# A change to a kernel

A Trainium2 kernel in raw Bass for eight cores. Each change is traced through the code before it is run; then its result is given, and at the end why.

## The inputs

From the reference program:

~~~python
kernel_name = 'mk_adj_seq_d4_adj_r2_3fea8d'
~~~

The reference program's inputs, by name, type and shape, before any split over the cores:

~~~text
x: float32 [8, 1024, 256]
adj: int32 [8, 1024, 1024]
L0_gnn_ln1_g: float32 [256]
L0_gnn_ln1_b: float32 [256]
L0_gnn_ln2_g: float32 [256]
L0_gnn_ln2_b: float32 [256]
L0_gnn_wq: float32 [256, 256]
L0_gnn_bq: float32 [256]
L0_gnn_wk: float32 [256, 256]
L0_gnn_bk: float32 [256]
L0_gnn_wv: float32 [256, 256]
L0_gnn_bv: float32 [256]
L0_gnn_wo: float32 [256, 256]
L0_gnn_bo: float32 [256]
L0_gnn_w1: float32 [256, 1024]
L0_gnn_b1: float32 [1024]
L0_gnn_w2: float32 [1024, 256]
L0_gnn_b2: float32 [256]
L1_gnn_W: float32 [512, 256]
L1_gnn_b: float32 [256]
L1_gnn_gamma: float32 [256]
L1_gnn_beta: float32 [256]
L2_gnn_Wq: float32 [256, 256]
L2_gnn_Wk: float32 [256, 256]
L2_gnn_Wv: float32 [256, 256]
L2_gnn_Wo: float32 [256, 256]
L2_gnn_bo: float32 [256]
L2_gnn_gamma: float32 [256]
L2_gnn_beta: float32 [256]
L3_gnn_Wq: float32 [2, 128, 256]
L3_gnn_bq: float32 [2, 128]
L3_gnn_Wk: float32 [2, 128, 256]
L3_gnn_bk: float32 [2, 128]
L3_gnn_Wc: float32 [2, 256, 256]
L3_gnn_ln_g: float32 [2, 256]
L3_gnn_ln_b: float32 [2, 256]
~~~

## The kernel

This version passes the check below. Parts that the changes do not touch are left out, as marked.

~~~python
import concourse.bass as bass
from concourse import mybir
from contextlib import ExitStack
F32 = mybir.dt.float32
F32R = mybir.dt.float32r
I32 = mybir.dt.int32
ALU = mybir.AluOpType
ACT = mybir.ActivationFunctionType
P = 128
D = 256
DC = D // P
BIG = 1.0e30
EPS = 1.0e-5
TURNED_BEFORE = 6
DV = D + 2
class Preload:
    def __init__(self, nc, ctx, N, w1, w2, w_fold, w_dir, gamma, beta, b1, b2):
        self.mask = ctx.enter_context(nc.sbuf_tensor("mask", [P, N // P, N], F32))
        flat = self.mask[:].rearrange("p t n -> p (t n)")
        self.places = [flat[:, i * DC * N:(i + 1) * DC * N] for i in range(4)]
        self.sources = (w1, w2, w_fold, w_dir)
        self.loaded = nc.alloc_semaphore(name="preloaded")
        self.rows = (gamma, beta, b1, b2)
        self.count = 16 * (3 + len(w_fold) + len(self.rows))
        self.col = ctx.enter_context(nc.sbuf_tensor("mlp_col", [P, 2, DC], F32))
        self.b1_col = ctx.enter_context(nc.sbuf_tensor("mlp_b1_col", [P, b1.shape[0] // P], F32))
        self.b2_row = ctx.enter_context(nc.sbuf_tensor("mlp_b2_row", [P, D], F32))
        self.w1, self.w2 = (place[:, 0:w.shape[0] // P * w.shape[1]].rearrange("p (c n) -> p c n", n=w.shape[1])
                            for place, w in zip(self.places, (w1, w2)))
        self.w_fold = [self.places[2][:, i * DC * D:(i + 1) * DC * D].rearrange("p (c n) -> p c n", n=D) for i in range(len(w_fold))]
        self.w_dir = self.places[3][:, 0:2 * DC * D].rearrange("p (j c n) -> p j c n", j=2, c=DC)
# ... lines 32 to 43 left out
class FirstNorm:
    def __init__(self, nc, ctx, x, z, tiles):
        def sb(name, shape):
            return ctx.enter_context(nc.sbuf_tensor(f"first_{name}", shape, F32))
        self.x, self.z, self.tiles = x, z, tiles
        self.stats, self.mean_var, self.c = sb("stats", [P, tiles, 6]), sb("mean_var", [P, tiles, 2]), sb("c", [P, 4, tiles])
        self.stats_part, self.stats_done, self.c_part, self.c_done, self.z_done = (
            nc.alloc_semaphore(name=f"first_{n}") for n in ("stats_part", "stats_done", "c_part", "c_done", "z_done"))
    def statistics(self, dve, t):
        dve.bn_stats(self.stats[:, t, :], self.x[:, t, :]).then_inc(self.stats_part, 1)
    def aggregate(self, dve):
        dve.wait_ge(self.stats_part, self.tiles)
        for t in range(self.tiles):
            dve.bn_aggr(self.mean_var[:, t, :], self.stats[:, t, :]).then_inc(self.stats_done, 1)
    def constants(self, pool, small):
        half, minus, eps = (small[:, k:k + 1].to_broadcast([P, self.tiles]) for k in range(3))
        pool.wait_ge(self.stats_done, self.tiles)
# ... lines 61 to 71 left out
class AttentionWeights:
    def __init__(self, nc, ctx, tag, wq, wk, wv, wo, bq, bk, bo, gamma, beta, score_scale, preload=None):
        def sb(name, shape, dt=F32):
            return ctx.enter_context(nc.sbuf_tensor(f"{tag}_{name}", shape, dt))
# ... lines 76 to 78 left out
        self.preload = preload
# ... lines 80 to 89 left out
        self.w_in, self.w_ps, self.w_part = (nc.alloc_semaphore(name=f"{tag}_{n}") for n in ("w_in", "w_ps", "w_part"))
# ... lines 91 to 93 left out
    def sync(self, sp):
        for raw, w in [] if self.preload else zip(self.raw, self.sources):
            sp.dma_start(raw[:], w.rearrange("(c p) n -> p c n", p=P)).then_inc(self.w_in, 16)
        sp.dma_start(self.gamma_row[:], self.gamma.partition_broadcast(P)).then_inc(self.w_in, 16)
        sp.dma_start(self.beta_row[:], self.beta.partition_broadcast(P)).then_inc(self.w_in, 16)
        if self.folded:
            sp.dma_start(self.bo_row[:], self.bo.partition_broadcast(P)).then_inc(self.w_in, 16)
        else:
            sp.dma_start(self.bqk[:, 0:1], self.bq.rearrange("(p o) -> p o", o=1)).then_inc(self.w_in, 16)
            sp.dma_start(self.bqk[:, 1:2], self.bk.rearrange("(p o) -> p o", o=1)).then_inc(self.w_in, 16)
    def fold(self, pe, j, m, banks):
# ... lines 105 to 109 left out
    def vector(self, dve, piece, banks=None):
        if piece == 0:
            dve.wait_ge(self.w_in, 16 * self.loads)
            if self.folded:
                for j in range(2):
                    dve.wait_ge(self.w_ps, j + 1)
                    dve.tensor_scalar(self.w_fold[j][:], banks[j][:].rearrange("p (c n) -> p c n", c=DC),
                                      self.score_scale if j == 0 else 1.0, None, ALU.mult).then_inc(self.w_part, 1)
            else:
                dve.tensor_scalar(self.raw[0][:], self.raw[0][:], self.score_scale, None, ALU.mult).then_inc(self.w_part, 1)
                dve.tensor_scalar(self.bqk[:, 0:1], self.bqk[:, 0:1], self.score_scale, None, ALU.mult).then_inc(self.w_part, 1)
        else:
            pairs = ([(self.w_fold[0], self.wq), (self.w_fold[1], self.wv)] if self.folded else
                     [(self.raw[0], self.wq), (self.raw[1], self.wk), (self.raw[2], self.wv)])
            full, (hi, lo) = pairs[piece - 1]
            dve.wait_ge(self.w_part, 2 * piece)
# ... lines 126 to 132 stand in the diff
    RING = 3
    QC = [DC if w.folded else 1 for w in weights]
    order = []
    for w, qc in zip(weights, QC):
# ... lines 137 to 143 stand in the diff
        return base[l] + max([i + 1 for i, f in enumerate(order[l]) if f[:len(kind)] == kind], default=0)
    def normed_by(g):
        return g // T * (T - 1) + min(g % T + 1, T - 1)
    with nc.cleanup_on_exit(), ExitStack() as ctx:
        def sb(name, shape, dt=F32):
            return ctx.enter_context(nc.sbuf_tensor(f"att_{name}", shape, dt))
        def pb(name, shape):
            return ctx.enter_context(nc.psum_tensor(f"att_{name}", shape, F32))
        def sem(name):
            return nc.alloc_semaphore(name=f"att_{name}")
# ... lines 154 to 157 left out
        kT = [(xT_hi, xT_lo) if w.folded else k_own for w in weights]
# ... lines 159 to 163 left out
        has_key = [sb(f"has_key{j}", [P, 1]) for j in range(2)]
        inv = sb("inv", [P, 2])
# ... lines 166 to 176 stand in the diff
        (proj_full, proj_hi, proj_lo, ones_made, score_full, bias_used, shifted, turned, exp_done, prob_high, prob_low_1,
         prob_low_2, out_full, out_read, has_key_made, inv_made, stats_part, stats_done, rstd_part, rstd_done, normed, new_part,
         new_done, res_biased, last_part, last_done) = (sem(n) for n in names.split())
        block = ctx.enter_context(nc.Block())
        xs = [x_in, x_other]
# ... lines 182 to 187 stand in the diff
            for t in range(T):
                if t < T - 1:
                    sp.wait_ge(new_done, normed_by(G - T + t))
                else:
                    sp.wait_ge(last_done, L)
                sp.dma_start(out_t[t], xs[L % 2][:, t, :]).then_inc(stored, 16)
            sp.wait_ge(stored, 16 * T)
        @block.gpsimd
        def _(pool):
# ... lines 197 to 216 left out
            def affine(g):
                l, t = divmod(g, T)
                w, new = weights[l], xs[(l + 1) % 2][:, t, :]
                pool.wait_ge(normed, normed_by(g))
# ... lines 221 to 226 stand in the diff
                    pool.tensor_tensor(xs[l % 2][:], xs[l % 2][:], w.bo_row[:].unsqueeze(1).to_broadcast([P, T, D]), ALU.add)\
                        .then_inc(res_biased, 1)
# ... lines 229 to 235 left out
        @block.scalar
        def _(act):
# ... lines 238 to 244 stand in the diff
                    dst, src = xT_hi[:, :, 2 * j * P:(2 * j + 2) * P], ps.rearrange("p (c n) -> p c n", c=DC)
                elif kind[0] == "Q":
                    dst, src, bias = qT_hi[:, kind[2], s], ps, 0.0 if w.folded else w.bqk[:, 0:1]
                elif kind[0] == "K":
                    dst, src, bias = kT[l][0][:, 0, s], ps, w.bqk[:, 1:2]
                else:
                    dst, src = v_hi[:, 2 * j:2 * j + 2, 0:D], ps.rearrange("p (t n) -> p t n", n=D)
                act.activation(dst, src, ACT.Identity, bias=bias).then_inc(proj_hi, 1)
            def exps(g):
                for h in range(2):
                    half = slice(h * T // 2, (h + 1) * T // 2)
                    act.wait_ge(turned, 2 * g + h + 1)
                    if g >= 2 and h == 0:
                        act.wait_ge(out_full, g - 1)
                    act.activation(prob[g % 2][:, half, :], ps_t[:, h * HALF:(h + 1) * HALF].rearrange("p (t n) -> p t n", n=P),
# ... lines 260 to 264 left out
            def normalise(g):
                l, t = divmod(g, T)
# ... lines 267 to 272 stand in the diff
                exps(l * T)
                end = (l + 1) * T
# ... lines 275 to 281 left out
        @block.tensor
        def _(pe):
            def three(out, l_hi, l_lo, r_hi, r_lo, n, last):
                pe.matmul(out, l_hi, r_hi, start=(n == 0), stop=False)
                pe.matmul(out, l_hi, r_lo, start=False, stop=False)
# ... lines 287 to 295 stand in the diff
                if kind[0] == "X":
                    if l > 0:
# ... lines 298 to 303 stand in the diff
                                              xs[l % 2][:, 2 * j + r, c * P:(c + 1) * P], ident[:])
# ... lines 305 to 310 stand in the diff
                            mm = three(ps[:, r * D:(r + 1) * D], xT_hi[:, c, ts], xT_lo[:, c, ts], w.wv[0][:, c, :],
                                       w.wv[1][:, c, :], c, DC - 1)
                else:
                    if not w.folded:
                        pe.wait_ge(w.w_part, w.steps)
                    if 4 * j + 2 >= TURNED_BEFORE or l > 0:
                        pe.wait_ge(proj_lo, place(l, ("X", 2 * j + 1)))
                    matrix = w.wq if kind[0] == "Q" else w.wk
# ... lines 319 to 322 left out
            def scores(g):
                l, t = divmod(g, T)
                if t == 0:
                    pe.wait_ge(proj_lo, max(place(l, kind) for kind in (("X",), ("K",), ("Q", 0))))
# ... lines 327 to 335 left out
            def turn(g):
                if g % T == 0:
                    pe.wait_ge(proj_lo, base[g // T + 1])
# ... lines 339 to 345 left out
            def weigh(g):
                if g == 0:
                    pe.wait_ge(ones_made, 3)
                else:
                    pe.wait_ge(out_read, g)
                for k in range(T):
                    if k == 0:
                        pe.wait_ge(prob_low_1, g + 1)
                    elif k == T // 2 or k == 3 * T // 4:
                        pe.wait_ge(prob_low_2, 2 * g + 4 * k // T - 1)
# ... lines 356 to 361 stand in the diff
                    fill(l, i)
                scores(first)
                fill(l, len(order[l]) - 1)
                scores(first + 1)
                turn(first)
                for g in range(first, end):
# ... lines 368 to 371 left out
                    if g >= end - EARLY and l + 1 < L:
                        fill(l + 1, g - end + EARLY)
# ... lines 374 to 379 stand in the diff
            inverses = 0
# ... lines 381 to 387 stand in the diff
                    s = slice(2 * j * P, (2 * j + 2) * P)
                    dst, src, hi = xT_lo[:, :, s], ps.rearrange("p (c n) -> p c n", c=DC), xT_hi[:, :, s]
                elif kind[0] == "Q":
                    dst, src, hi = qT_lo[:, kind[2], s], ps, qT_hi[:, kind[2], s]
                    bias = None if w.folded else w.bqk[:, 0:1]
                elif kind[0] == "K":
                    dst, src, hi, bias = kT[l][1][:, 0, s], ps, kT[l][0][:, 0, s], w.bqk[:, 1:2]
# ... lines 395 to 397 left out
                if bias is None:
                    dve.tensor_tensor(dst, src, hi.bitcast(F32), ALU.subtract).then_inc(proj_lo, 1)
                else:
                    dve.scalar_tensor_tensor(dst, src, bias, hi.bitcast(F32), ALU.add, ALU.subtract).then_inc(proj_lo, 1)
# ... lines 402 to 415 left out
            def finish(g):
                nonlocal inverses
                l, t = divmod(g, T)
                dve.wait_ge(out_full, g + 1)
                dve.reciprocal(inv[:, 0:1], ps_o[:, D:D + 1]).then_inc(inv_made, 1)
# ... lines 421 to 433 left out
                dve.scalar_tensor_tensor(y[g % 2][:], ps_o[:, 0:D], iv, xs[l % 2][:, t, :], ALU.mult, ALU.add).then_inc(out_read, 1)
            def statistics(g):
                dve.wait_ge(out_read, g + 1)
# ... lines 437 to 450 left out
            for l in range(L):
# ... lines 452 to 458 left out
                for g in range(first, end):
# ... lines 460 to 473 left out
                    if l == 0 and g < weights[1].pieces:
                        for w in weights[1:]:
# ... lines 476 to 478 left out
def make_mask(dve, mask, t):
    return dve.tensor_scalar(mask[:, t, :], mask[:, t, :].bitcast(I32), 0.0, -BIG, ALU.is_equal, ALU.mult)
# ... lines 481 to 486 stand in the diff
    NP = XB + YB
# ... lines 488 to 494 stand in the diff
            return ctx.enter_context(nc.psum_tensor(f"{tag}_{name}", shape, F32))
        def sem(name):
            return nc.alloc_semaphore(name=f"{tag}_{name}")
        w_hi, w_lo = w_parts
        bias_row, gamma_row, beta_row = sb("bias_row", [P, D]), sb("gamma_row", [P, D]), sb("beta_row", [P, D])
        ident, small = consts
# ... lines 501 to 510 left out
        ring = [pb(f"ring{i}", [P, HALF]) for i in range(RING)]
        ps_o = [pb(f"ps_o{i}", [P, 2, HALF]) for i in range(2)]
        names = ("rows_in kind_const_made ones_made proj_full proj_hi proj_lo kind1_made kind2_part kind2_made out_full out_read "
                 "fin_part stats_done rstd_part rstd_done normed new_part new_done mask_made")
        (rows_in, kind_const_made, ones_made, proj_full, proj_hi, proj_lo, kind1_made, kind2_part, kind2_made, out_full, out_read,
         fin_part, stats_done, rstd_part, rstd_done, normed, new_part, new_done, mask_made) = (sem(n) for n in names.split())
# ... lines 517 to 523 stand in the diff
                return ps.rearrange("p (j n) -> p j n", j=2), y_hi[:, n - XB, :, 0:D], y_lo[:, n - XB, :, 0:D]
            if n >= NP + NEXT:
                kind, j = PROJECTED_BEFORE[n - NP - NEXT][0], PROJECTED_BEFORE[n - NP - NEXT][-1]
                if kind == "Q":
                    return ps, nextQ[0][:, j, 0:HALF], nextQ[1][:, j, 0:HALF]
                return ps.rearrange("p (t n) -> p t n", n=D), nextV[0][:, 2 * j:2 * j + 2, 0:D], nextV[1][:, 2 * j:2 * j + 2, 0:D]
# ... lines 530 to 537 stand in the diff
                sp.dma_start(adj_sb[t % 2][:], adjT[0, t]).then_inc(adj_in[t % 2], 16)
            load_adj(0)
            load_adj(1)
            sp.dma_start(mask[:, EARLY_MASKS:T, :].bitcast(I32), adj_t[:, EARLY_MASKS:T, :]).then_inc(mask_in, 16)
            for t in range(T - 2):
# ... lines 543 to 550 stand in the diff
                pool.tensor_tensor(ln_c[:, 0:1], mean_var[:, 1:2], small[:, 2:3], ALU.add).then_inc(rstd_part, 1)
                pool.wait_ge(rstd_part, 3 * t + 1)
                pool.tensor_tensor(ln_c[:, 1:2], ln_c[:, 0:1], small[:, 0:1], ALU.pow).then_inc(rstd_part, 1)
                pool.wait_ge(rstd_part, 3 * t + 2)
                pool.tensor_tensor(ln_c[:, 3:4], mean_var[:, 0:1], ln_c[:, 1:2], ALU.mult).then_inc(rstd_part, 1)
                pool.wait_ge(rstd_part, 3 * t + 3)
                pool.tensor_tensor(ln_c[:, 2:3], ln_c[:, 3:4], small[:, 1:2], ALU.mult).then_inc(rstd_done, 1)
                if t < T - 1:
                    pool.wait_ge(normed, t + 1)
# ... lines 560 to 567 stand in the diff
                act.activation(hi, ps, ACT.Identity).then_inc(proj_hi, 1)
            def make_kind2(t):
                j = t % 2
# ... lines 571 to 573 left out
                if t >= 2:
                    act.wait_ge(out_full, t - 1)
# ... lines 576 to 586 left out
                normalise(t)
            for i in range(NEXT - 1):
                high(NP + i)
# ... lines 590 to 597 stand in the diff
                return pe.matmul(out, l_lo, r_hi, start=False, stop=(n == last))
            def turn(n, src, i):
                for c in range(DC):
                    for j in range(2):
                        mm = pe.transpose(ring[n % RING][:, (2 * c + j) * P:(2 * c + j + 1) * P],
                                          src[:, 2 * i + j, c * P:(c + 1) * P], ident[:])
                mm.then_inc(proj_full, 1)
            def turn_next(i):
                pe.wait_ge(proj_lo, NP + i - RING + 1)
                pe.wait_ge(new_done, 2 * i + 2)
                turn(NP + i, x_new, i)
            def project_next(n):
                kind, j = PROJECTED_BEFORE[n - NP - NEXT][0], PROJECTED_BEFORE[n - NP - NEXT][-1]
                pe.wait_ge(proj_lo, max(n - RING + 1, NP + 2))
# ... lines 612 to 623 left out
            def aggregate(t):
                j = t % 2
                pe.wait_ge(kind1_made, t + 1)
                if t >= 2:
                    pe.wait_ge(out_read, t - 1)
                for d, kind in ((0, kind1), (1, kind2)):
                    if d == 1:
                        pe.wait_ge(kind2_made, t + 1)
                    for k in range(T):
                        if t == 0 and d == 0:
                            pe.wait_ge(proj_lo, XB + k + 1)
                        pe.matmul(ps_o[j][:, d, 0:DV], kind[j][:, k, :], y_hi[:, k, d, :], start=(k == 0), stop=False)
                        mm = pe.matmul(ps_o[j][:, d, 0:DV], kind[j][:, k, :], y_lo[:, k, d, :], start=False, stop=(k == T - 1))
                mm.then_inc(out_full, 1)
            pe.wait_ge(ones_made, 3)
            for n in range(NP):
                if n >= RING:
                    pe.wait_ge(proj_lo, n - RING + 1)
                if n < XB:
                    turn(n, x_tok, n)
                else:
                    pe.wait_ge(proj_lo, (n - XB) // 2 + 1)
                    s = slice((n - XB) * P, (n - XB + 1) * P)
                    for c in range(DC):
                        mm = three(ring[n % RING][:].rearrange("p (j n) -> p j n", j=2), xT_hi[:, c, s], xT_lo[:, c, s],
# ... lines 649 to 652 left out
            for i in range(NEXT - 1):
                turn_next(i)
            aggregate(T - 1)
# ... lines 656 to 663 stand in the diff
            dve.memset(y_hi[:, :, :, D + 1:DV].bitcast(F32), 0.0).then_inc(ones_made, 1)
            dve.memset(y_lo[:, :, :, D:DV].bitcast(F32), 0.0).then_inc(ones_made, 1)
            def low(n):
                ps, hi, lo = parts_of(n)
                dve.wait_ge(proj_hi, n + 1)
                dve.tensor_tensor(lo, ps, hi.bitcast(F32), ALU.subtract).then_inc(proj_lo, 1)
            def make_kind1(t):
                j = t % 2
                dve.wait_ge(adj_in[j], 16 * (t // 2 + 1))
                if t >= 2:
                    dve.wait_ge(out_full, t - 1)
                dve.tensor_scalar(kind1[j][:], adj_sb[j][:], 1.0, None, ALU.is_equal).then_inc(kind1_made, 1)
            def finish(t):
                j = t % 2
                dve.wait_ge(out_full, t + 1)
                dve.tensor_scalar(cnt[:], ps_o[j][:, :, D:D + 1], TINY, None, ALU.add).then_inc(fin_part, 1)
# ... lines 680 to 682 left out
                dve.scalar_tensor_tensor(mean1[:], ps_o[j][:, 0, 0:D], inv[:, 0, :], bias_row[:], ALU.mult, ALU.add).then_inc(fin_part, 1)
                dve.wait_ge(fin_part, 5 * t + 3)
                dve.scalar_tensor_tensor(mean12[:], ps_o[j][:, 1, 0:D], inv[:, 1, :], mean1[:], ALU.mult, ALU.add).then_inc(fin_part, 1)
# ... lines 686 to 688 left out
                dve.scalar_tensor_tensor(y[:], mean12[:], 0.0, x_tok[:, t, :], ALU.max, ALU.add).then_inc(out_read, 1)
                dve.wait_ge(out_read, t + 1)
# ... lines 691 to 693 left out
            for n in range(NP):
# ... lines 695 to 697 left out
                if n in MASKS_AT:
                    dve.wait_ge(mask_in, 16)
                    make_mask(dve, mask, EARLY_MASKS + MASKS_AT.index(n)).then_inc(mask_made, 1)
            dve.wait_ge(rows_in, 16 * 3)
            for t in range(T):
                if t + 2 < T:
                    make_kind1(t + 2)
                if t == T - 1:
                    for i in range(NEXT - 1):
                        low(NP + i)
# ... lines 708 to 710 left out
            low(NP + NEXT - 1)
            dve.wait_ge(fin_part, 5 * T + 1)
            dve.wait_ge(rstd_part, 3 * T - 1)
# ... lines 714 to 719 stand in the diff
EARLY_TILES = 2
EDGE = 0.1
Q_PARTS, K_PARTS = (0, 0, 1), (0, 1, 0)
PARTS = len(Q_PARTS)
class HeadsBias:
    def __init__(self, nc, ctx, tag, adj, N):
        def sb(name, shape, dt=F32):
            return ctx.enter_context(nc.sbuf_tensor(f"{tag}_{name}", shape, dt))
        self.N = N
        self.adj_t = adj[0].rearrange("(t p) m -> t p m", p=P)
        self.edges = [sb(f"edges{j}", [P, N]) for j in range(2)]
        self.bias = [sb(f"bias{j}", [P, N]) for j in range(2)]
        self.adj_in = [nc.alloc_semaphore(name=f"{tag}_adj_in{j}") for j in range(2)]
        self.mask_made, self.edge_made, self.bias_made = (
            nc.alloc_semaphore(name=f"{tag}_{n}") for n in ("mask_made", "edge_made", "bias_made"))
# ... lines 735 to 753 left out
def heads_project(nc, tag, consts, x_in, x_tok, qT, kT, q_stack, k_stack, qk_in, v, bias, g1, b1, wq, bq, wk, bk, wv, bv, N):
    T = N // P
    HALF = 512
    RING = 7
    SCALE = -float(HD) ** -0.5
    HT = T // 2
# ... lines 760 to 763 left out
    with nc.cleanup_on_exit(), ExitStack() as ctx:
        def sb(name, shape, dt=F32):
            return ctx.enter_context(nc.sbuf_tensor(f"{tag}_{name}", shape, dt))
        def sem(name):
            return nc.alloc_semaphore(name=f"{tag}_{name}")
# ... lines 769 to 783 left out
        ring = [ctx.enter_context(nc.psum_tensor(f"{tag}_ring{i}", [P, HALF], F32)) for i in range(RING)]
# ... lines 785 to 792 left out
        block = ctx.enter_context(nc.Block())
# ... lines 794 to 798 left out
        def _(sp):
            for j in range(XQ):
                part = slice(j * T // XQ, (j + 1) * T // XQ)
                sp.dma_start(x_tok[:, part, :], x_t[:, part, :]).then_inc(x_loaded[j], 16)
                if j == XQ // 2 - 1:
                    sp.dma_start(w_raw[1][:], wk.rearrange("(c p) n -> p c n", p=P)).then_inc(w_in[1], 16)
            for i, w in ((0, wq), (2, wv)):
                sp.dma_start(w_raw[i][:], w.rearrange("(c p) n -> p c n", p=P)).then_inc(w_in[i], 16)
            sp.dma_start(bv_row[:], bv.partition_broadcast(P)).then_inc(bv_in, 16)
            for g in range(2):
                bias.load(sp, g)
            for c in range(DC):
                sp.wait_ge(low, AT["K", c, 1] + 1)
                stack_chunk(sp, k_stack, kT, K_PARTS, qk_in[c], c, slice(0, N))
                sp.wait_ge(low, max(AT["K", c, 1], AT["Q", c, 0]) + 1)
                stack_chunk(sp, q_stack, qT, Q_PARTS, qk_in[c], c, slice(0, EARLY_TILES * P))
        @block.gpsimd
        def _(pool):
            pool.memset(ident[:], 0.0).then_inc(ready, 1)
            for k, value in enumerate((-0.5, -1.0, EPS)):
                pool.memset(small[:, k:k + 1], value).then_inc(ready, 1)
            pool.wait_ge(ready, 4)
            pool.affine_select(out=ident[:], in_=ident[:], compare_op=ALU.not_equal, fill=1.0,
                               base=0, pattern=[[-1, P]], channel_multiplier=1).then_inc(ready, 1)
            for j in range(2):
                half = slice(j * HT, (j + 1) * HT)
                e = [small[:, k:k + 1].to_broadcast([P, HT]) for k in range(3)]
                pool.wait_ge(stats_done, (j + 1) * HT)
                pool.tensor_tensor(ln_c[:, 0, half], mean_var[:, half, 1], e[2], ALU.add).then_inc(rstd_part, 1)
                pool.wait_ge(rstd_part, 3 * j + 1)
                pool.tensor_tensor(ln_c[:, 1, half], ln_c[:, 0, half], e[0], ALU.pow).then_inc(rstd_part, 1)
                pool.wait_ge(rstd_part, 3 * j + 2)
                pool.tensor_tensor(ln_c[:, 3, half], mean_var[:, half, 0], ln_c[:, 1, half], ALU.mult).then_inc(rstd_part, 1)
                pool.wait_ge(rstd_part, 3 * j + 3)
                pool.tensor_tensor(ln_c[:, 2, half], ln_c[:, 3, half], e[1], ALU.mult).then_inc(rstd_done, 1)
            bias.make_bias(pool, 0)
        @block.scalar
        def _(act):
# ... lines 837 to 844 left out
            for n, tile in enumerate(SEQ):
                if tile == ("K", 0, 0):
                    normalise(1)
                if tile[0] == "V":
                    continue
                act.wait_ge(full, n + 1)
                if tile[0] == "X":
                    ts = slice(2 * tile[1] * P, (2 * tile[1] + 2) * P)
                    act.activation(zT_hi[:, :, ts], ring[n % RING][:].rearrange("p (c n) -> p c n", c=DC), ACT.Identity).then_inc(high, 1)
# ... lines 854 to 860 left out
                if tile == ("Q", 1, 0):
# ... lines 862 to 864 left out
        def _(pe):
# ... lines 866 to 891 left out
            for n, tile in enumerate(SEQ):
                kind = tile[0]
                ps = ring[n % RING]
                if n >= RING:
                    pe.wait_ge(low, n - RING + 1)
# ... lines 897 to 916 left out
                else:
# ... lines 918 to 923 left out
                    pe.wait_ge(low, AT["X", 2 * k + 1] + 1)
# ... lines 925 to 930 left out
                if tile == ("X", 3):
# ... lines 932 to 936 left out
        def _(dve):
            def statistics(j):
                tiles = range(j * HT, (j + 1) * HT)
# ... lines 940 to 978 left out
            for n, tile in enumerate(SEQ):
# ... lines 980 to 995 left out
                if tile == ("V", 0):
# ... lines 997 to 1000 left out
                if tile[0] == "V":
                    dve.wait_ge(full, n + 1)
                else:
                    dve.wait_ge(high, n + 1 - sum(done[0] == "V" for done in SEQ[:n]))
                if tile[0] == "X":
# ... lines 1006 to 1008 left out
                elif tile[0] == "V":
# ... lines 1010 to 1021 left out
                if tile == ("Q", 1, 0):
                    bias.make_mask(dve, 0)
class HeadsBuffers:
    def __init__(self, nc, ctx, tag, N):
        def sb(name, shape, dt=F32):
            return ctx.enter_context(nc.sbuf_tensor(f"{tag}_{name}", shape, dt))
        T, NG = N // P, H // GROUP
        self.wo = sb("wo_raw", [P, DC, D]), sb("wo_hi", [P, DC, D], F32R), sb("wo_lo", [P, DC, D], F32R)
        self.bo_row = sb("bo_row", [P, D])
        self.score = [sb(f"score{i}", [P, N]) for i in range(3)]
        self.row_min = [sb(f"row_min{i}", [P, 1]) for i in range(3)]
        self.prob = [sb(f"prob{i}", [P, N]) for i in range(2)]
        self.sums = [sb(f"sums{j}", [P, H]) for j in range(3)]
        self.probT = [sb(f"probT{m}", [P, GROUP, T, P]) for m in range(2)]
        self.outT = sb("outT", [P, NG, P])
        self.inv, self.att = sb("inv", [P, H, 1]), sb("att", [P, H, HD])
        self.attT = sb("attT_hi", [P, DC, P], F32R), sb("attT_lo", [P, DC, P], F32R)
def heads_and_mlp(nc, tag, consts, x_res, x_new, qT, kT, q_stack, k_stack, qk_in, v, bias, buffers, preload, first_norm, wo, bo,
                  fold, w_dir_parts, adj, N):
    T = N // P
    HALF = 512
    NG = H // GROUP
    STEPS = T * H
    LAST = STEPS - 1
    with nc.cleanup_on_exit(), ExitStack() as ctx:
        def sem(name):
            return nc.alloc_semaphore(name=f"{tag}_{name}")
# ... lines 1049 to 1051 left out
        with ExitStack() as banks:
            def pb(name, shape):
                return banks.enter_context(nc.psum_tensor(f"{tag}_{name}", shape, F32))
            ps_s = [pb(f"ps_s{j}", [P, N]) for j in range(2)]
            ps_t = [pb(f"ps_t{i}", [P, HALF]) for i in range(3)]
            ps_o = pb("ps_o", [P, 2, NG, P])
# ... lines 1058 to 1066 left out
        def bank(*use):
            return ps_t[slot_at[use] % len(ps_t)]
# ... lines 1069 to 1072 left out
        block = ctx.enter_context(nc.Block())
        @block.sync
        def _(sp):
            for c in range(DC):
                stack_chunk(sp, q_stack, qT, Q_PARTS, qk_in[DC], c, slice(EARLY_TILES * P, N))
            sp.dma_start(wo_raw[:], wo.rearrange("(c p) n -> p c n", p=P)).then_inc(w_in, 16)
            sp.dma_start(bo_row[:], bo.partition_broadcast(P)).then_inc(w_in, 16)
            for g in range(2, T):
                sp.wait_ge(taken, (g - 1) * H)
                bias.load(sp, g)
            for landed in qk_in:
                sp.wait_ge(landed, 16 * 2 * PARTS)
            preload.load(sp)
            sp.wait_ge(score_full, STEPS)
            mlp.sync(sp)
        @block.gpsimd
        def _(pool):
            bias.make_bias(pool, 1)
            pool.wait_ge(w_in, 16 * 2)
            pool.tensor_tensor(x_res[:], x_res[:], bo_row[:].unsqueeze(1).to_broadcast([P, T, D]), ALU.add).then_inc(res_ready, 1)
            bias.make_bias(pool, 2)
            pool.tensor_copy(wo_hi[:], wo_raw[:]).then_inc(w_part, 1)
            pool.wait_ge(w_part, 1)
            pool.tensor_tensor(wo_lo[:], wo_raw[:], wo_hi[:].bitcast(F32), ALU.subtract).then_inc(w_split, 1)
            for g in range(3, T):
                bias.make_bias(pool, g)
            first_norm.constants(pool, consts[1])
            mlp.gpsimd(pool)
        @block.scalar
        def _(act):
# ... lines 1103 to 1109 left out
            def evacuate(n):
                act.wait_ge(turned, 2 * n + 1)
                act.activation(probT[n // GROUP % 2][:, n % GROUP, 0:T // 2, :],
                               bank("turn", n, 0)[:].rearrange("p (t n) -> p t n", n=P), ACT.Copy).then_inc(evac_a, 1)
# ... lines 1114 to 1143 left out
        def _(pe):
# ... lines 1145 to 1160 left out
            def wait_free(*use):
# ... lines 1162 to 1164 left out
                last = slots[i - len(ps_t)]
                if last[0] == "turn":
                    pe.wait_ge((evac_a, evac_d)[last[2]], last[1] + 1)
                elif last[0] == "raw":
                    pe.wait_ge(att_done, last[1] + 1)
                elif last[0] == "att":
                    pe.wait_ge(attT_low, last[1] + 1)
                else:
                    pe.wait_ge(x_done, last[1] + 1)
# ... lines 1174 to 1234 left out
            pe.wait_ge(preload.loaded, preload.count)
# ... lines 1236 to 1241 left out
        def _(dve):
# ... lines 1243 to 1251 left out
            def evacuate(n):
                dve.wait_ge(turned, 2 * n + 2)
                dve.tensor_copy(probT[n // GROUP % 2][:, n % GROUP, T // 2:T, :],
                                bank("turn", n, 1)[:].rearrange("p (t n) -> p t n", n=P)).then_inc(evac_d, 1)
# ... lines 1256 to 1266 left out
            def add_residual(g):
                dve.wait_ge(wo_full, g + 1)
                dve.wait_ge(res_ready, 1)
                dve.tensor_tensor(x_new[:, g, :], bank("out", g)[:, 0:D], x_res[:, g, :], ALU.add).then_inc(x_done, 1)
# ... lines 1271 to 1303 left out
class FeedForward:
    def __init__(self, nc, ctx, tag, consts, x_tok, x_out, preload, following, w_dir_parts, first_norm, adj, N):
        def sb(name, shape, dt=F32):
            return ctx.enter_context(nc.sbuf_tensor(f"{tag}_{name}", shape, dt))
        def pb(name, shape):
            return ctx.enter_context(nc.psum_tensor(f"{tag}_{name}", shape, F32))
        def sem(name):
            return nc.alloc_semaphore(name=f"{tag}_{name}")
        self.HALF = HALF = 512
        self.CT = CT = HALF // P
        self.NC = N // HALF
        self.preload, self.following, self.w_dir_parts, self.first_norm = preload, following, w_dir_parts, first_norm
# ... lines 1316 to 1329 left out
        self.ps_o = [pb(f"ps_o{i}", [P, HALF]) for i in range(2)]
# ... lines 1331 to 1337 left out
        self.z_done, self.res_done, self.out_full, self.x_done, self.mask_made, self.table_loaded = (
            sem(n) for n in "z_done res_done out_full x_done mask_made table_loaded".split())
        self.mask_in = [sem(f"mask_in{i}") for i in range(EARLY_MASKS // 2)]
    def sync(self, sp):
        self.following.sync(sp)
        for i, (split, count) in enumerate(((self.w1_split, 2), (self.w2_split, 2), (self.following.w_ps, 2))):
            sp.wait_ge(split, count)
            sp.dma_start(self.preload.mask[:, 2 * i:2 * i + 2, :].bitcast(I32), self.adj_t[:, 2 * i:2 * i + 2, :]).then_inc(self.mask_in[i], 16)
    def gpsimd(self, pool):
        CT, ln_c, mean_var = self.CT, self.ln_c, self.mean_var
        half, minus, eps = (self.small[:, k:k + 1].to_broadcast([P, CT]) for k in range(3))
        def norm_consts(c):
            pool.wait_ge(self.stats_done, c * CT)
            pool.tensor_tensor(ln_c[:, 0, :], mean_var[:, :, 1], eps, ALU.add).then_inc(self.rstd_part, 1)
            pool.wait_ge(self.rstd_part, 3 * c - 2)
            pool.tensor_tensor(ln_c[:, 1, :], ln_c[:, 0, :], half, ALU.pow).then_inc(self.rstd_part, 1)
            pool.wait_ge(self.rstd_part, 3 * c - 1)
            pool.tensor_tensor(ln_c[:, 3, :], mean_var[:, :, 0], ln_c[:, 1, :], ALU.mult).then_inc(self.rstd_part, 1)
            pool.wait_ge(self.rstd_part, 3 * c)
            pool.tensor_tensor(ln_c[:, 2, :], ln_c[:, 3, :], minus, ALU.mult).then_inc(self.rstd_done, 1)
        def residual(c):
            if c > 0:
                pool.wait_ge(self.z_done, CT * c)
            pool.tensor_tensor(self.x_c[c], self.x_c[c], self.preload.b2_row[:].unsqueeze(1).to_broadcast([P, CT, D]), ALU.add)\
                .then_inc(self.res_done, 1)
        pool.wait_ge(self.h_low, 1)
        residual(0)
        for c in range(1, self.NC):
            norm_consts(c)
            residual(c)
    def w1_high_part(self, act, k):
        act.wait_ge(self.preload.loaded, self.preload.count)
        act.activation(self.w1[0][:, :, self.w1_half[k]], self.preload.w1[:, :, self.w1_half[k]], ACT.Identity).then_inc(self.w1_high, 1)
    def w2_high_part(self, act, k):
        part = self.w2_half[k]
        act.activation(self.w2[0][:, part, :], self.preload.w2[:, part, :], ACT.Identity).then_inc(self.w2_high, 1)
# ... lines 1374 to 1379 left out
    def scalar(self, act):
# ... lines 1381 to 1383 left out
        for c in range(self.NC):
            for f in range(FT):
# ... lines 1386 to 1389 left out
                act.activation(h[f % 2][:], self.ps_h[f % 2][:], ACT.Gelu, bias=self.preload.b1_col[:, f:f + 1]).then_inc(self.h_gelu, 1)
# ... lines 1391 to 1411 left out
    def tensor(self, pe):
        CT, ps_h, ps_o = self.CT, self.ps_h, self.ps_o
# ... lines 1414 to 1430 left out
        def output(c, t, f):
# ... lines 1432 to 1438 left out
            if f == FT - 1:
                mm.then_inc(self.out_full, 1)
# ... lines 1441 to 1471 left out
    def vector(self, dve):
        CT, NC, h, (h_hi, h_lo) = self.CT, self.NC, self.h, self.h_parts
        stats, mean_var, w_dir_parts, preload = self.stats, self.mean_var, self.w_dir_parts, self.preload
        self.w1_low_part(dve, 1)
        for c in range(NC):
            last = c == NC - 1
# ... lines 1478 to 1495 left out
            for t in range(CT):
# ... lines 1497 to 1499 left out
                dve.wait_ge(self.out_full, CT * c + t + 1)
                dve.tensor_tensor(self.x_new[c][:, t, :], self.ps_o[t % 2][:, 0:D], self.x_c[c][:, t, :], ALU.add).then_inc(self.x_done, 1)
# ... lines 1502 to 1507 left out
                if last and t == 0:
                    dve.tensor_copy(w_dir_parts[0][:], preload.w_dir).then_inc(self.w_part, 1)
                if last and t == 1:
                    dve.wait_ge(self.w_part, 1)
                    dve.tensor_tensor(w_dir_parts[1][:], preload.w_dir, w_dir_parts[0][:].bitcast(F32), ALU.subtract).then_inc(self.w_part, 1)
                if last and 2 * t < EARLY_MASKS:
                    dve.wait_ge(self.mask_in[t], 16)
                    for m in (2 * t, 2 * t + 1):
                        make_mask(dve, preload.mask, m).then_inc(self.mask_made, 1)
def graph_net(nc, x, adj, adj_turned, ln1_g, ln1_b, ln2_g, ln2_b, wq0, bq0, wk0, bk0, wv0, bv0, wo0, bo0, w1, b1, w2, b2,
              w_dir, b_dir, gamma1, beta1, wq2, wk2, wv2, wo2, bo2, gamma2, beta2, wq3, bq3, wk3, bk3, wc3, gamma3, beta3,
              out):
    B, N, _ = x.shape
    out_stored = nc.alloc_semaphore(name="out_stored")
    T = N // P
    L, _, F = wq3.shape
    with ExitStack() as tokens:
        x_a, x_b = (tokens.enter_context(nc.sbuf_tensor(f"x_{n}", [P, T, D], F32)) for n in "ab")
        consts = [tokens.enter_context(nc.sbuf_tensor(n, [P, w], F32)) for n, w in (("ident", P), ("small", 3))]
        preload = Preload(nc, tokens, N, w1, w2, (wq2, wk2, wv2, wo2), w_dir, ln2_g, ln2_b, b1, b2)
        with ExitStack() as heads:
            qT, kT = (preload.parts(i, N) for i in range(2))
# ... lines 1530 to 1533 left out
            bias = HeadsBias(nc, heads, "bias", adj, N)
            first_norm = FirstNorm(nc, heads, x_b, x_a, T // 2)
            heads_project(nc, "proj", consts, x, x_a, qT, kT, q_stack, k_stack, qk_in, v, bias, ln1_g, ln1_b, wq0, bq0, wk0, bk0, wv0, bv0, N)
            buffers = HeadsBuffers(nc, heads, "heads", N)
        fold = AttentionWeights(nc, tokens, "fold_w", wq2, wk2, wv2, wo2, None, None, bo2, gamma2, beta2, float(D) ** -0.5, preload)
        w_dir_parts = [tokens.enter_context(nc.sbuf_tensor(f"w_dir_{part}", [P, 2, DC, D], F32R)) for part in ("hi", "lo")]
        heads_and_mlp(nc, "heads", consts, x_a, x_b, qT, kT, q_stack, k_stack, qk_in, v, bias, buffers, preload, first_norm, wo0, bo0,
# ... lines 1541 to 1550 stand in the diff
            "L2_gnn_Wq", "L2_gnn_Wk", "L2_gnn_Wv", "L2_gnn_Wo", "L2_gnn_bo", "L2_gnn_gamma", "L2_gnn_beta",
            "L3_gnn_Wq", "L3_gnn_bq", "L3_gnn_Wk", "L3_gnn_bk", "L3_gnn_Wc", "L3_gnn_ln_g", "L3_gnn_ln_b"]
def build_program(nc, shapes):
    args = []
    for name, (shape, dtype) in shapes.items():
        args.append(nc.dram_tensor(name, list(shape), dtype, kind="ExternalInput").ap())
    args.append(nc.dram_tensor("out", list(shapes["x"][0]), F32, kind="ExternalOutput").ap())
    graph_net(nc, *args)
def kernel(**inputs):
# ... lines 1560 to 1562 left out
    x, adj = np.asarray(inputs["x"]), np.asarray(inputs["adj"])
    B, N, _ = adj.shape
    adj_turned = adj.reshape(B, N // 128, 128, N // 128, 128).transpose(0, 1, 4, 3, 2)
# ... lines 1566 to 1577 left out
~~~

## The check

Each version is built for the chip and then run in the instruction-level simulator with its race detector on. The run must end, and the outputs must be finite and agree with the reference within bounds. A version can fail by a data race, a semaphore race, a deadlock, NaN or inf, wrong values, a read of memory that it has not written, or a refusal by the build. The simulator fills memory that was never written with NaN and refuses most reads of bytes that still belong to an earlier tile. The race detector takes semaphore waits and drains, with what follows from them, as order. Queue order serves between TensorE's matmuls and transposes, except in the row-tile case below; on another engine it does not order a compute instruction's write after an earlier compute instruction's read, whatever the distance. It also counts as data races, when nothing orders them, two engines on one PSUM bank and 32-partition quadrant, reads included; two matmuls from different row tiles of one tiling mode into one bank and quadrant; and two Pool instructions in which different Q7 cores both read or both write the same 16 partitions, the cores being counted from each operand's start partition. A wait on an engine's compute instruction covers its earlier compute instructions. Most reads of SBUF or PSUM bytes last written under another tensor's name are refused, padding included.

## Change 1, to the kernel above

~~~diff
--- before.py
+++ after.py
@@ -126,7 +126,7 @@
             dve.tensor_copy(hi[:], full[:]).then_inc(self.w_part, 1)
             dve.wait_ge(self.w_part, 2 * piece + 1)
             dve.tensor_tensor(lo[:], full[:], hi[:].bitcast(F32), ALU.subtract).then_inc(self.w_part, 1)
-def attention_layers(nc, consts, x_in, x_other, out, stored, mask, xT, qT, v, weights, N):
+def attention_layers(nc, consts, direction, x_in, x_other, out, stored, mask, xT, qT, v, weights, N):
     T = N // P
     HALF = 512
     L = len(weights)
@@ -137,7 +137,7 @@
         q0, q1 = ([("Q", h, m) for m in range(qc)] for h in range(2))
         k0, k1 = ([("K", h, 0)] * (not w.folded) for h in range(2))
         order.append([("X", 0), ("X", 1), ("X", 2)] + q0 + k0 + [("V", 0), ("V", 1), ("X", 3), ("V", 2)] + k1 + q1 + [("V", 3)])
-    order[0] = [f for f in order[0] if f not in PROJECTED_BEFORE and f not in [("X", i) for i in range(TURNED_BEFORE // 2)]]
+    order[0] = [("V", 1), ("V", 2), ("X", 3), ("Q", 1, 0), ("Q", 1, 1), ("V", 3)]
     base = [sum(len(o) for o in order[:l]) for l in range(L + 1)]
     EARLY = 2
     def place(l, kind):
@@ -166,11 +166,14 @@
         y = [sb(f"y{j}", [P, D]) for j in range(2)]
         stats, mean_var = sb("stats", [P, 6]), [sb(f"mean_var{j}", [P, 2]) for j in range(2)]
         ln_c = [sb(f"ln_c{j}", [P, 4]) for j in range(2)]
-        ps_s = [pb(f"ps_s{j}", [P, N]) for j in range(2)]
+        ps_p = pb("ps_p", [P, HALF])
+        ps_o = pb("ps_o", [P, HALF])
+        ps_s = [pb("ps_s0", [P, N])]
         ps_t = pb("ps_t", [P, N])
-        ps_o = pb("ps_o", [P, HALF])
-        ps_p = pb("ps_p", [P, HALF])
+        ps_s.append(pb("ps_s1", [P, N]))
         ring = [ps_p[:], ps_t[:, 0:HALF], ps_t[:, HALF:2 * HALF]]
+        def bank(l, i):
+            return ring[(base[l] + i + (l == 0)) % RING]
         names = ("proj_full proj_hi proj_lo ones_made score_full bias_used shifted turned exp_done prob_high prob_low_1 "
                  "prob_low_2 out_full out_read has_key_made inv_made stats_part stats_done rstd_part rstd_done normed new_part "
                  "new_done res_biased last_part last_done")
@@ -182,6 +185,8 @@
         G = L * T
         @block.sync
         def _(sp):
+            direction.sync(sp)
+            sp.wait_ge(direction.out_full, T)
             for w in weights[1:]:
                 w.sync(sp)
             out_t = out[0].rearrange("(t p) d -> t p d", p=P)
@@ -221,6 +226,7 @@
                 pool.tensor_tensor(new, new, w.gamma_row[:], ALU.mult).then_inc(new_part, 1)
                 pool.wait_ge(new_part, normed_by(g))
                 pool.tensor_tensor(new, new, w.beta_row[:], ALU.add).then_inc(new_done, 1)
+            direction.gpsimd(pool)
             for l, w in enumerate(weights):
                 if w.folded:
                     pool.wait_ge(proj_full, place(l, ("X",)))
@@ -238,7 +244,7 @@
             def high(l, i):
                 kind, n, w = order[l][i], base[l] + i, weights[l]
                 act.wait_ge(proj_full, n + 1)
-                ps = ring[n % RING]
+                ps = bank(l, i)
                 j, bias = kind[1], 0.0
                 s = slice(j * HALF, (j + 1) * HALF)
                 if kind[0] == "X":
@@ -267,6 +273,7 @@
                 act.wait_ge(rstd_done, g + 1)
                 act.activation(xs[(l + 1) % 2][:, t, :], y[g % 2][:], ACT.Identity, bias=ln_c[g % 2][:, 2:3],
                                scale=ln_c[g % 2][:, 1:2]).then_inc(normed, 1)
+            direction.scalar(act)
             for l in range(L):
                 for i in range(EARLY if l else 0, len(order[l])):
                     high(l, i)
@@ -287,9 +294,11 @@
                 return pe.matmul(out, l_lo, r_hi, start=False, stop=(n == last))
             def fill(l, i):
                 kind, n, w, j = order[l][i], base[l] + i, weights[l], order[l][i][1]
-                ps = ring[n % RING]
+                ps = bank(l, i)
                 if n >= RING:
                     pe.wait_ge(proj_lo, n - RING + 1)
+                elif n == RING - 1:
+                    pe.wait_ge(direction.proj_lo, direction.tiles)
                 if l > 0 and 0 < i < RING:
                     pe.wait_ge(exp_done, 2 * l * T)
                 s = slice(j * HALF, (j + 1) * HALF)
@@ -298,6 +307,8 @@
                         pe.wait_ge(new_done, normed_by((l - 1) * T + 2 * j + 1))
                         if j == T // 2 - 1:
                             pe.wait_ge(last_done, l)
+                    else:
+                        pe.wait_ge(direction.new_done, T)
                     for c in range(DC):
                         for r in range(2):
                             mm = pe.transpose(ps[:, (2 * c + r) * P:(2 * c + r + 1) * P],
@@ -305,6 +316,8 @@
                 elif kind[0] == "V":
                     if 2 * j >= TURNED_BEFORE or l > 0:
                         pe.wait_ge(proj_lo, place(l, ("X", j)))
+                    elif i == 1:
+                        pe.wait_ge(direction.proj_lo, direction.tiles - len(PROJECTED_BEFORE))
                     for r in range(2):
                         ts = slice((2 * j + r) * P, (2 * j + r + 1) * P)
                         for c in range(DC):
@@ -356,6 +369,8 @@
                     mm = three(ps_o[:, 0:DV], prob_hi[g % 2][:, k, :], prob_lo[g % 2][:, k, :], v_hi[:, k, :], v_lo[:, k, :],
                                k, T - 1)
                 mm.then_inc(out_full, 1)
+            direction.tensor(pe)
+            pe.wait_ge(direction.out_read, T - 1)
             for l in range(L):
                 first, end = l * T, (l + 1) * T
                 for i in range(EARLY if l else 0, len(order[l]) - 1):
@@ -374,6 +389,7 @@
                     weigh(g)
         @block.vector
         def _(dve):
+            direction.vector(dve)
             dve.memset(v_hi[:, :, D:D + 1].bitcast(F32), 1.0).then_inc(ones_made, 1)
             dve.memset(v_hi[:, :, D + 1:DV].bitcast(F32), 0.0).then_inc(ones_made, 1)
             dve.memset(v_lo[:, :, D:DV].bitcast(F32), 0.0).then_inc(ones_made, 1)
@@ -381,7 +397,7 @@
             def low(l, i):
                 kind, n, w = order[l][i], base[l] + i, weights[l]
                 dve.wait_ge(proj_hi, n + 1)
-                ps = ring[n % RING]
+                ps = bank(l, i)
                 j, bias = kind[1], None
                 s = slice(j * HALF, (j + 1) * HALF)
                 if kind[0] == "X":
@@ -481,6 +497,10 @@
 KINDS_AT = (7, 9)
 MASKS_AT = (8, 10)
 PROJECTED_BEFORE = [("Q", 0, 0), ("Q", 0, 1), ("V", 0)]
+class Direction:
+    def __init__(self, sync, gpsimd, scalar, tensor, vector, out_full, out_read, proj_lo, new_done, tiles):
+        self.sync, self.gpsimd, self.scalar, self.tensor, self.vector = sync, gpsimd, scalar, tensor, vector
+        self.out_full, self.out_read, self.proj_lo, self.new_done, self.tiles = out_full, out_read, proj_lo, new_done, tiles
 def direction_layer(nc, tag, consts, nextT, nextQ, nextV, following, x_tok, x_new, adj, mask, adjT, w_parts, bias, gamma, beta, N):
     T = N // P
     XB, YB = T // 2, T
@@ -488,7 +508,7 @@
     RING = 4
     HALF = 512
     NEXT = TURNED_BEFORE // 2
-    with nc.cleanup_on_exit(), ExitStack() as ctx:
+    with ExitStack() as ctx:
         def sb(name, shape, dt=F32):
             return ctx.enter_context(nc.sbuf_tensor(f"{tag}_{name}", shape, dt))
         def pb(name, shape):
@@ -517,7 +537,6 @@
         adj_in = [sem(f"adj_in{j}") for j in range(2)]
         mask_in = sem("mask_in")
         adj_t = adj[0].rearrange("(t p) m -> p t m", p=P)
-        block = ctx.enter_context(nc.Block())
         def parts_of(n):
             ps = ring[n % RING][:]
             if XB <= n < NP:
@@ -530,8 +549,7 @@
             (hi, lo), i = ((xT_hi, xT_lo), n) if n < XB else (nextT, n - NP)
             s = slice(2 * i * P, (2 * i + 2) * P)
             return ps.rearrange("p (c n) -> p c n", c=DC), hi[:, :, s], lo[:, :, s]
-        @block.sync
-        def _(sp):
+        def sync(sp):
             for dst, src in ((bias_row, bias), (gamma_row, gamma), (beta_row, beta)):
                 sp.dma_start(dst[:], src.partition_broadcast(P)).then_inc(rows_in, 16)
             def load_adj(t):
@@ -543,8 +561,7 @@
                 sp.wait_ge(kind1_made, t + 1)
                 sp.wait_ge(kind2_made, t + 1)
                 load_adj(t + 2)
-        @block.gpsimd
-        def _(pool):
+        def gpsimd(pool):
             pool.wait_ge(rows_in, 16 * 3)
             for t in range(T):
                 pool.wait_ge(stats_done, t + 1)
@@ -560,8 +577,7 @@
                     pool.tensor_tensor(x_new[:, t, :], x_new[:, t, :], gamma_row[:], ALU.mult).then_inc(new_part, 1)
                     pool.wait_ge(new_part, t + 1)
                     pool.tensor_tensor(x_new[:, t, :], x_new[:, t, :], beta_row[:], ALU.add).then_inc(new_done, 1)
-        @block.scalar
-        def _(act):
+        def scalar(act):
             def high(n):
                 ps, hi, _ = parts_of(n)
                 act.wait_ge(proj_full, n + 1)
@@ -590,8 +606,7 @@
             normalise(T - 2)
             for n in range(NP + NEXT - 1, NP + NEXT + len(PROJECTED_BEFORE)):
                 high(n)
-        @block.tensor
-        def _(pe):
+        def tensor(pe):
             def three(out, l_hi, l_lo, r_hi, r_lo, n, last):
                 pe.matmul(out, l_hi, r_hi, start=(n == 0), stop=False)
                 pe.matmul(out, l_hi, r_lo, start=False, stop=False)
@@ -656,8 +671,7 @@
             turn_next(NEXT - 1)
             for n in range(NP + NEXT, NP + NEXT + len(PROJECTED_BEFORE)):
                 project_next(n)
-        @block.vector
-        def _(dve):
+        def vector(dve):
             dve.memset(kind_const[:, 0:1], -2.0).then_inc(kind_const_made, 1)
             dve.memset(kind_const[:, 1:2], 1.0).then_inc(kind_const_made, 1)
             dve.memset(y_hi[:, :, :, D:D + 1].bitcast(F32), 1.0).then_inc(ones_made, 1)
@@ -714,6 +728,7 @@
             dve.scalar_tensor_tensor(x_new[:, T - 1, :], y[:], ln_c[:, 1:2], beta_row[:], ALU.mult, ALU.add).then_inc(new_done, 1)
             for n in range(NP + NEXT, NP + NEXT + len(PROJECTED_BEFORE)):
                 low(n)
+        return Direction(sync, gpsimd, scalar, tensor, vector, out_full, out_read, proj_lo, new_done, NP + NEXT + len(PROJECTED_BEFORE))
 H = 8
 HD = D // H
 GROUP = P // HD
@@ -1541,10 +1556,10 @@
                       fold, w_dir_parts, adj, N)
         xT, qT = ([tokens.enter_context(nc.sbuf_tensor(f"{n}T_{part}", [P, DC, N], F32R)) for part in ("hi", "lo")] for n in "xq")
         v = [tokens.enter_context(nc.sbuf_tensor(f"v_{part}", [P, T, DV], F32R)) for part in ("hi", "lo")]
-        direction_layer(nc, "dir", consts, xT, qT, v, fold, x_a, x_b, adj, preload.mask, adj_turned, w_dir_parts, b_dir, gamma1, beta1, N)
+        direction = direction_layer(nc, "dir", consts, xT, qT, v, fold, x_a, x_b, adj, preload.mask, adj_turned, w_dir_parts, b_dir, gamma1, beta1, N)
         last = [AttentionWeights(nc, tokens, f"att{k}_w", wq3[k], wk3[k], wc3[k], None, bq3[k], bk3[k], None, gamma3[k],
                                  beta3[k], float(F) ** -0.5) for k in range(L)]
-        attention_layers(nc, consts, x_b, x_a, out, out_stored, preload.mask, xT, qT, v, [fold] + last, N)
+        attention_layers(nc, consts, direction, x_b, x_a, out, out_stored, preload.mask, xT, qT, v, [fold] + last, N)
 _WEIGHTS = ["L0_gnn_ln1_g", "L0_gnn_ln1_b", "L0_gnn_ln2_g", "L0_gnn_ln2_b",
             "L0_gnn_wq", "L0_gnn_bq", "L0_gnn_wk", "L0_gnn_bk", "L0_gnn_wv", "L0_gnn_bv", "L0_gnn_wo", "L0_gnn_bo",
             "L0_gnn_w1", "L0_gnn_b1", "L0_gnn_w2", "L0_gnn_b2", "L1_gnn_W", "L1_gnn_b", "L1_gnn_gamma", "L1_gnn_beta",
~~~

### Trace

**Step 1. Hunks in order.**
- `attention_layers` gains `direction`.
- `order[0]` becomes a literal of six fills, with V2 before X3.
- The PSUM tensors are allocated in a new order, and `bank(l, i)` shifts the ring by one for layer 0.
- SP runs `direction.sync(sp)`, waits `direction.out_full` for T, then runs `w.sync(sp)` for the later weights.
- Pool, ACT, PE and DVE each run the direction part first. PE then waits `direction.out_read` for T - 1.
- `fill` gains waits on `direction.proj_lo` and `direction.new_done`.
- `Direction` carries closures. `direction_layer` loses its `Block` and `cleanup_on_exit`, and its `ExitStack` now closes before any of its instructions is issued.
- `graph_net` passes the object on.

**Step 2. Sizes.** X tiles run from 0 to 3 with two token tiles each, so T = 8 and N = 1024. XB = 4, YB = 8, NP = 12, NEXT = 3, and `tiles` = 12 + 3 + 3 = 18. `low(n)` runs for n = 0..17, so `direction.proj_lo` ends at 18. The constant agrees.

**Step 3. PSUM overlap.** The direction layer holds ring 0..3 in banks 0-3, `ps_o[0]` in 4-5 and `ps_o[1]` in 6-7. Attention, laid over the same space, gets `ps_p` 0, `ps_o` 1, `ps_s0` 2-3, `ps_t` 4-5, `ps_s1` 6-7. Does an early fill meet a live direction bank?
- n = 0 takes ring[1], bank 4, and n = 1 takes ring[2], bank 5. Both belonged to `ps_o[0]`, last used at t = 6. `pe.wait_ge(direction.out_read, T - 1)` waits for 7, which finish(6) raises with its final op, after its `ps_o` reads.
- n = 2 takes ring[0], bank 0. `elif n == RING - 1` waits for proj_lo 18, after which every direction ring bank has been read.
- `scores` waits for attention's `proj_lo` ≥ place X = 3. DVE issues those lows after all of `direction.vector`, so banks 2-3 and 6-7 are free, finish(7) included.

**Step 4. Ring arithmetic.** Layer 0 uses rings 1, 2, 0, 1, 2, 0. n = 3 waits for proj_lo 1, the release of n = 0; n = 5 waits for 3, the release of n = 2. base[1] = 6, so layer 1 starts at ring[0], last used by n = 5, while its own wait asks only for 4. Is that short? `turn(0)` has already waited for `base[1]` = 6 on PE, before any `fill(1, 0)`. The gap is closed. n = 7 and 8 wait for 5 and 6, enough for rings 1 and 2, whose previous fills were n = 3 and 4. The `exp_done` wait covers the turns in `ps_t`.

**Step 5. Data for the first fills.** V1 reads xT of X1, which is direction low 13 and needs count 14. V1 has no new wait, but `project_next` already waited on PE for at least NP + 2 = 14. V2 is i = 1 and waits for 18 - 3 = 15, which covers X2. X3 waits `direction.new_done` 8: seven increments by Pool, one by DVE for tile 7. That is the full total, so no partial set meets it. Pool's residual add to `x_b` waits for `proj_full` 3, behind X3's transposes. Q1 and V3 wait on place X3 = 3.

**Step 6. v columns.** The DVE memsets of `v_hi[:, :, D:DV]` now follow the direction's lows into columns 0:D. The columns are disjoint, and `weigh(0)` waits for `ones_made` 3.

**Step 7. SBUF overlap.** `with ExitStack() as ctx` closes at the return, so the direction's SBUF is free for reuse. `last = [AttentionWeights(... tokens ...)]` is allocated next, then the `att_` tensors. The first tensors of the direction layer are printed: `bias_row, gamma_row, beta_row`, 1 KiB each at the base of the freed region. The later weights start at that same base if freed space is reused in order, as the PSUM reordering supposes. Who still reads those bytes when SP writes?

SP's gate is `sp.wait_ge(direction.out_full, T)`, met when PE ends aggregate(7). Next come `sp.dma_start(raw[:], ...)` for three weights of 2 KiB per partition, the gamma and beta broadcasts, and the two bias columns.

After out_full = 8, still outstanding on DVE:
- `finish(7)` starts with `dve.wait_ge(self-layer out_full, 8)`, the very same value;
- it then reads `bias_row` in the `mean1` op and writes and reads cnt, inv, mean12 and y;
- the closing op reads `beta_row`, y and `ln_c`.

On Pool, tile 6 may still multiply by `gamma_row` and add `beta_row`, and tile 7's constants read `mean_var`.

Does any other wait order SP after these? `direction.sync` waits only on kind1_made and kind2_made for t up to 5. Between the out_full wait and `w.sync` there is nothing. out_full says that PE has consumed the kinds and `y_hi`/`y_lo`; it says nothing of DVE's or Pool's later reads. `new_done` ≥ 8 is awaited by PE only.

**Step 8. How far the unseen lines matter.** The allocation order inside AttentionWeights (lines 80 to 89) is left out. With `raw` first, raw[0] lies over bias_row and gamma_row, and raw[1] begins on beta_row. If the hi/lo parts came first, the DMAs would fall further up, where the direction's order (lines 501 to 510) is also left out. Then `y_hi`, already dead at out_full = 8, might be all that is hit. With `raw` first the conflict is a DMA write beside unordered DVE and Pool reads. The Trainium skill's page on DMA gives about 2 µs fixed cost for a transfer, but the detector goes by order and not by luck.

**Step 9. Other reuse.** DVE, ACT and Pool writes to `att_` tensors come after the first scores. Those lie behind X3, whose fill waited for direction proj_lo 18 and new_done 8, and ACT and DVE inherit that through proj_full and proj_hi. These look ordered. No cyclic wait appears: the direction part depends on nothing later.

**Step 10. Weighing.** PSUM reuse, ring shift and data waits close. The open place is SP's weight loads, gated by out_full when the last finish, Pool's tile 6 and the closing DVE op still read the direction's rows. A data race on SBUF is expected there; a stale-name read would be its second face. A pass remains possible if the left-out allocation order puts only dead bytes under those DMAs.

Verdict before the run: it fails with a data race (chance of passing: 30 in 100).

### Result

The version failed with a data race.

~~~text
RaceCondition: Single-core race (core 0)
WRITE(att0_w_w_raw0) without proper synchronization with prior op READ(dir_bias_row) which is DVE instruction #436, but this WRITE is only synchronized with DVE instructions through #431. The current op is SDMA packets on HWDGE queue of SP (qSPDynamicHW) engines 0,1,2,3,4,5,6,7,8,9,10,11,12,13,14,15 (#65 on engine 0).
Prior Instruction I-6538 : DVE TensorScalarPtr wait:S[dir_fin_part]>=32 out=[dt.float32@dir_mean1_set:[[256, 128], [1, 256]]] in=[dt.float32@dir_ps_o0_set:[[1024, 128], [1, 256]], dt.float32@dir_inv_set:[[2, 128], [1, 1]], dt.float32@dir_bias_row_set:[[256, 128], [1, 256]]] op0=AluOpType.mult reverse0=False op1=AluOpType.add reverse1=False apply_transpose=False is_tensor_scalar_addr=False is_scalar_tensor_tensor=True is_tensor_tensor_scan=False negate_second_output=False  update:S[dir_fin_part]++1
Current Instruction I-3611 :  SP DMACopy wait:S[dir_out_full]>=8 out=[dt.float32@att0_w_w_raw0_set:[[256, 128], [128, 2], [1, 128]]] in=[dt.float32@L3_gnn_Wq_set:[[128, 128], [16384, 2], [1, 128]]] queue=qSPDynamicHW mode=Copy oob_is_err=True cce_op=AluOpType.bypass single_packet=False ant_dge_precooked=True  update:S[att0_w_w_in]+=16
~~~

## Trying a fix

Step 7 found it: `att0_w_w_raw0`, released by `dir_out_full` >= 8, overwrites `dir_bias_row` under DVE #436, while only #431 is ordered. SP needs `new_done` T, and the closing DVE op must wait for `rstd_done` T, because `rstd_part` 3 * T - 1 omits Pool's last two operations.

~~~diff
--- before.py
+++ after.py
@@ -187,5 +187,5 @@
         def _(sp):
             direction.sync(sp)
-            sp.wait_ge(direction.out_full, T)
+            sp.wait_ge(direction.new_done, T)
             for w in weights[1:]:
                 w.sync(sp)
@@ -725,5 +725,5 @@
             low(NP + NEXT - 1)
             dve.wait_ge(fin_part, 5 * T + 1)
-            dve.wait_ge(rstd_part, 3 * T - 1)
+            dve.wait_ge(rstd_done, T)
             dve.scalar_tensor_tensor(x_new[:, T - 1, :], y[:], ln_c[:, 1:2], beta_row[:], ALU.mult, ALU.add).then_inc(new_done, 1)
             for n in range(NP + NEXT, NP + NEXT + len(PROJECTED_BEFORE)):
~~~

The full `new_done` count of 8 covers Pool's seven affine tiles and DVE's closing op, which now follows all four Pool operations of tile 7. Pool adds one `rstd_done` per tile, and that chain needs nothing later from DVE or SP, so no cycle appears. The remaining risk is an early write to an `att_` tensor, or a bank conflict, in left-out lines that the first race hid. Chance of passing: 80 in 100.

The patched version passed the check.

The run bears out that `new_done` T cures the reported race: DVE's closing op, which gives one of the eight counts, stands after every `mean1` op. The patched version was not run on a chip. "must wait for `rstd_done` T" is not shown by the run. For its own operands from `ln_c` the closing op needs only `ln_c[:, 1:2]`, made by `rstd_part` 23. The hunk orders Pool's last two operations of tile 7, which use `mean_var` and `ln_c` in the freed space, before the reuse. Whether anything is written over those two tensors while Pool uses them rests on left-out allocation lines.

## Why change 1 failed

The check's rule decides: between SP's DMA and other engines only waits and drains, with what follows from them, give order. Before the change `direction_layer` had its own `Block`, and these loads stood in a later one; how a Block's end orders engines is not printed. A chip can be harmed too: the Trainium skill's overview page calls unsynchronised access a real hazard. Whether the DMA would win there is not run.

The trace in hindsight. Step 7 decided it: `out_full` says nothing of DVE's later reads of the rows.

Its list of outstanding work, "`finish(7)` starts with", is incomplete. `aggregate(7)` waits only for `out_read` 6, which `finish(5)` raises, so `finish(6)` is open too. The reported read is its `mean1` op, which waits for 32 = 5·6 + 2.

Step 3, "raises with its final op", is false: `dve.wait_ge(out_read, t + 1)` and further lines stand after that op. The printed `ps_o` reads do come before it, so the closing of step 3 holds.

Step 7, "three weights of 2 KiB per partition", is false: `raw0` is [128, 2, 128] fp32, 256 words, 1 KiB.

Step 8, "raw[0] lies over bias_row and gamma_row", is false: 1 KiB covers one row. `raw[1]` on `gamma_row`, not `beta_row`, is likely.

Step 8 rested on left-out allocation order; the result settles that `raw0` meets `bias_row`. The stale-name read raised in step 10 was not reported. The patched version, with two waits changed, supports the closings of steps 3 to 6. For step 9 it is weaker support, since the `rstd_done` wait also orders Pool's last operations before the later reuse.

To carry over. When two layers are merged into one block and the first layer's SBUF is freed early, check that every later write into that space is ordered, by waits or drains or by what follows from them, after the last reads and writes of the old tensors on the same bytes, on every engine. A wait for the PE stage that feeds the last readers does not give that order.
